# GNN aggregation and MLP, batch norm, then top-two mixture of experts

A Trainium2 kernel in raw Bass, and a series of changes to it. Each change is traced through the code, then its result is given.

The kernel normalises node rows into `xn`, stores them to `xn_dram`, and gathers source rows group by group, 512 edges at a time, into the slots of `rows_all`. For each group ScalarE builds a one-hot matrix over a 64-node window, TensorE multiplies it with the gathered rows into a PSUM bank, and VectorE adds the bank into `agg`; groups that span several windows take extra steps. Inside the same loop TensorE and VectorE run the two-layer MLP on columns of `agg` whose groups are finished, using banks 4 to 6. Batch norm, a residual, a second normalisation and an expert stage with indirect DMA scatter follow. The engines run separate streams that are ordered by counting semaphores such as `slot_free`, `onehot_ready`, `win_mm`, `win_done` and `h_done`.

## The inputs

The reference program's inputs, by name, type and shape:

~~~text
x: float32 [3125, 256]
src: int32 [53125]
dst: int32 [53125]
L0_gnn_eps: float32 [1]
L0_gnn_W1: float32 [256, 512]
L0_gnn_b1: float32 [512]
L0_gnn_W2: float32 [512, 256]
L0_gnn_b2: float32 [256]
L0_gnn_gamma: float32 [256]
L0_gnn_beta: float32 [256]
L0_ffn_Wg: float32 [256, 8]
L0_ffn_bg: float32 [8]
L0_ffn_W1: float32 [8, 256, 1024]
L0_ffn_b1: float32 [8, 1024]
L0_ffn_W2: float32 [8, 1024, 256]
L0_ffn_b2: float32 [8, 256]
~~~

## The kernel

This version passes the check below. Parts that the changes do not touch are left out, as marked.

~~~python
import concourse.bass as bass
from concourse import mybir
from contextlib import ExitStack
def gnn_moe_block(nc, x, src, dst, eps, g_w1, g_b1, g_w2, g_b2, gamma, beta,
                  wg, bg, e_w1, e_b1, e_w2, e_b2, out):
    fp32 = mybir.dt.float32
    i32 = mybir.dt.int32
    ALU = mybir.AluOpType
    ACT = mybir.ActivationFunctionType
    AX = mybir.AxisListType
    N, D = x.shape
    E = src.shape[0]
    NE, _, H = e_w1.shape
    GH = g_w1.shape[1]
    P = 128
    K = D // P
    GM = GH // P
    EM = H // P
    T = -(-N // P)
    NP = T * P
    LAST = N - (T - 1) * P
    CH = 4
    GE = CH * P
    G = -(-E // GE)
    GFULL = E // GE
    GREST = E - GFULL * GE
    W = 64
    SLOTS = 8
    BANKS = 4
    assert G % SLOTS == 0 and G <= P and GREST > 0
    FAR = 8192.0
    PIECE = 5
    NPIECE = T // PIECE
    MC = 256
    MG = -(-N // MC)
    AC = MG * MC
    MLAST = N - (MG - 1) * MC
    IT = G // SLOTS
    assert NP + W <= AC
    RT = 256
    RH = RT // P
    CAP = (-(-N // RT) + 1) * RT
    ROW = D + 4
    META = D
    BIG = 1.0e6
    BN_EPS = 1e-5
    WOPS = 7
    xn_dram = nc.dram_tensor("xn_dram", [NP, D], fp32, kind="Internal").ap()
    slots_dram = nc.dram_tensor("slots_dram", [NE * CAP, ROW], fp32, kind="Internal").ap()
    y_dram = nc.dram_tensor("y_dram", [2 * NP, D], fp32, kind="Internal").ap()
    ctx = ExitStack()
    with ctx:
        def sb(name, shape, dt=fp32):
            return ctx.enter_context(nc.sbuf_tensor(name, shape, dt))
        def sem(name):
            return ctx.enter_context(nc.semaphore(name))
        x_sb = sb("x_sb", [P, T, D])
        xn = sb("xn", [P, T, ROW])
        agg = sb("agg", [P, K, AC])
        ident = sb("ident", [P, P])
        ones = sb("ones", [P, P])
        upper = sb("upper", [P, P])
        iota_w = sb("iota_w", [P, W])
        win_off = sb("win_off", [P, NP // W])
        near_k = sb("near_k", [P, CH])
        reverse = sb("reverse", [G, G])
        rows_all = sb("rows_all", [P, SLOTS, CH * D])
        rows = [rows_all[:, s, :].rearrange("p (c d) -> p c d", d=D) for s in range(SLOTS)]
        onehot = [sb(f"onehot{s}", [P, CH, W]) for s in range(SLOTS)]
        idx = [sb(f"idx{s}", [P, CH], i32) for s in range(SLOTS)]
        src_i = sb("src_i", [G, GE], i32)
        dst_i = sb("dst_i", [G, GE], i32)
        src_f = rows_all[0:G, 0, 0:GE]
        dst_f = rows_all[0:G, 0, GE:2 * GE]
        dst_real = rows_all[0:G, 1, 0:GE]
        dminmax = sb("dminmax", [G, 2])
        dspread = sb("dspread", [G, 2, P])
        wmin = sb("wmin", [P, G])
        span = sb("span", [P, G])
        rem = sb("rem", [P, G])
        steps = sb("steps", [P, G])
        srcT = sb("srcT", [P, G * CH])
        below = sb("below", [P, G * CH])
        tab_step = sb("tab_step", [P, G + 1], i32)
        tab_win = sb("tab_win", [P, G], i32)
        ahead = sb("ahead", [P, G])
        tab_mlp = sb("tab_mlp", [P, IT + 2], i32)
        stats = sb("stats", [P, T, 6])
        mv = sb("mv", [P, T, 2])
        rstd = sb("rstd", [P, T])
        nbias = sb("nbias", [P, T])
        veps = sb("veps", [P, T])
        nmean = sb("nmean", [P, T])
        halves = sb("halves", [P, T])
        xn_flat = xn[:, :, :].rearrange("p t c -> p (t c)")
        gw1 = xn_flat[:, 0:K * GH].rearrange("p (k h) -> p k h", h=GH)
        gw2 = xn_flat[:, K * GH:K * GH + GM * D].rearrange("p (m d) -> p m d", d=D)
        hid = xn_flat[:, K * GH + GM * D:K * GH + GM * D + GM * MC].rearrange("p (m c) -> p m c", c=MC)
        bnst = sb("bnst", [P, K, MG, 6])
        bnmv = sb("bnmv", [P, K, 2])
        bnsc = sb("bnsc", [P, K])
        bnsh = sb("bnsh", [P, K])
        NB = NE * EM + GM + 3 * K
        brows = sb("brows", [NB, P])
        bcol = sb("bcol", [P, NB])
        B_G1, B_G2, B_GA, B_BE = NE * EM, NE * EM + GM, NE * EM + GM + K, NE * EM + GM + 2 * K
        epsb = sb("epsb", [P, 1])
        bgb = sb("bgb", [P, NE])
        b2b = sb("b2b", [P, NE, D])
        wgs = sb("wgs", [P, K, NE])
        xT = [sb(f"xT{b}", [P, K, P]) for b in range(2)]
        lg = sb("lg", [P, T, NE])
        lg2 = sb("lg2", [P, T, NE])
# ... lines 114 to 154 left out
        ps = [ctx.enter_context(nc.psum_tensor(f"ps{b}", [P, 512], fp32)) for b in range(8)]
        l_edges, l_small, l_gw, l_pads = sem("l_edges"), sem("l_small"), sem("l_gw"), sem("l_pads")
        l_x = [sem(f"l_x{q}") for q in range(NPIECE)]
        l_w = [sem(f"l_w{b}") for b in range(2)]
        xn_stored = sem("xn_stored")
        pads_set, x_pad_set, consts, pool_seq, dve_seq, act_seq = (
            sem(n) for n in ("pads_set", "x_pad_set", "consts", "pool_seq", "dve_seq", "act_seq"))
        dst_ready, src_ready, lists_T, table_ready, bias_T, bias_ready = (
            sem(n) for n in ("dst_ready", "src_ready", "lists_T", "table_ready", "bias_T", "bias_ready"))
        mv_ready, rstd_ready, xn_ready, xn_T, agg_set = (
            sem(n) for n in ("mv_ready", "rstd_ready", "xn_ready", "xn_T", "agg_set"))
        slot_free, idx_ready, near_ready, onehot_ready, win_mm, win_done = (
            sem(n) for n in ("slot_free", "idx_ready", "near_ready", "onehot_ready", "win_mm", "win_done"))
        rows_in = [sem(f"rows_in{s}") for s in range(SLOTS)]
        mm1_done, relu_done, mm2_done, h_done, bn_ready, bn_var, bn_rstd = (
            sem(n) for n in ("mm1_done", "relu_done", "mm2_done", "h_done", "bn_ready", "bn_var", "bn_rstd"))
        bn_applied, h_T, res_done, mv2_ready, rstd2_ready, xn2_ready, xn2_T, xT_ready, gate_done = (
            sem(n) for n in ("bn_applied", "h_T", "res_done", "mv2_ready", "rstd2_ready", "xn2_ready", "xn2_T",
                             "xT_ready", "gate_done"))
        diff_ready, exp_ready, mask_ready, rank_mm, route_ready, slots_in, pads_in = (
            sem(n) for n in ("diff_ready", "exp_ready", "mask_ready", "rank_mm", "route_ready", "slots_in", "pads_in"))
        xs_in, xs_T, xsT_ready, meta_ready, e_mm1, gelu_done, e_mm2, expert_done, wsel_ready, y_ready, ybuf_free = (
            sem(n) for n in ("xs_in", "xs_T", "xsT_ready", "meta_ready", "e_mm1", "gelu_done", "e_mm2",
                             "expert_done", "wsel_ready", "y_ready", "ybuf_free"))
        pe_waited = sem("pe_waited")
        pool_waited, shift_ready = sem("pool_waited"), sem("shift_ready")
        y_out, y_seq, bn_chunks = sem("y_out"), sem("y_seq"), sem("bn_chunks")
        y_in = [sem(f"y_in{q}") for q in range(NPIECE)]
        out_ready, out_stored = sem("out_ready"), sem("out_stored")
        block = ctx.enter_context(nc.Block())
        def rows_of(t0, t1):
            return slice(t0 * P, t1 * P)
        def piece_io(eng, sems, load, t0, t1, dram, tile):
            full = min(t1, T - 1)
            a, b = tile[:, t0:full, 0:D], dram[rows_of(t0, full), :].rearrange("(t p) d -> p t d", p=P)
            eng.dma_start(*((a, b) if load else (b, a))).then_inc(sems, 16)
            if t1 == T:
                a, b = tile[0:LAST, T - 1, 0:D], dram[(T - 1) * P:N, :]
                eng.dma_start(*((a, b) if load else (b, a))).then_inc(sems, 16)
        def table(eng, tab, i, lo, hi):
            return eng.value_load(tab[0:1, bass.ds(i, 1)], min_val=lo, max_val=hi)
        MAXSTEP = G * (NP // W + 1) + 1
        MAXTILE = NE * (-(-N // RT)) + 1
        def window(first, step, first_step, most):
            return nc.s_assert_within(first + (step - first_step) * W, 0, most,
                                      skip_runtime_bounds_check_because="a window starts at or before the last node")
        def extra_steps(eng, s0, s1, body):
            with eng.If(s1 > s0 + 1):
                with eng.Fori(s0 + 1, s1) as s:
                    body(s)
            eng.nop()
        def y_pair(t0, t1):
            second = agg[:, :, :].rearrange("p k n -> p (k n)")[:, 0:T * D].rearrange("p (t d) -> p t d", d=D)
            return xn[:, t0:t1, 0:D], second[:, t0:t1, :]
        def copy_xT(act, t):
            act.wait_ge(xn2_T, t + 1)
            if t >= 2:
                act.wait_ge(gate_done, t - 1)
            act.activation(xT[t % 2][:, :, :], ps[4 + t % 2][:, 0:K * P].rearrange("p (k c) -> p k c", c=P), ACT.Copy)\
               .then_inc(xT_ready, 1)
        def complete_columns(eng, i, body):
            n0 = table(eng, tab_mlp, IT + 1 - i, 0, MG)
            n1 = table(eng, tab_mlp, IT - i, 0, MG)
            with eng.If(n1 > n0):
                with eng.Fori(n0, n1) as n:
                    body(n)
            eng.nop()
        def remaining_columns(eng, body):
            n0 = table(eng, tab_mlp, 1, 0, MG)
            with eng.If(n0 < MG - 1):
                with eng.Fori(n0, MG - 1) as n:
                    body(n)
            eng.nop()
        @block.sync
        def _(sp):
            sp.wait_ge(pads_set, 2)
            for i, (lst, dram) in enumerate(((dst_i, dst), (src_i, src))):
                sp.dma_start(lst[0:GFULL, :], dram[0:GFULL * GE].rearrange("(g e) -> g e", e=GE)).then_inc(l_edges, 16)
                sp.dma_start(lst[GFULL:G, 0:GREST], dram[GFULL * GE:E].rearrange("(g e) -> g e", g=1)).then_inc(l_edges, 16)
            for q in range(NPIECE):
                if q == NPIECE - 1:
                    sp.wait_ge(x_pad_set, 1)
                piece_io(sp, l_x[q], True, q * PIECE, (q + 1) * PIECE, x, x_sb)
            sp.dma_start(brows[0:B_G1, :], e_b1.rearrange("e (m p) -> (e m) p", p=P)).then_inc(l_small, 16)
            for at, v in ((B_G1, g_b1), (B_G2, g_b2), (B_GA, gamma), (B_BE, beta)):
                n = v.shape[0] // P
                sp.dma_start(brows[at:at + n, :], v.rearrange("(m p) -> m p", p=P)).then_inc(l_small, 16)
            sp.dma_start(bgb[:, :], bg.rearrange("(a e) -> a e", a=1).broadcast_to((P, NE))).then_inc(l_small, 16)
            sp.dma_start(wgs[:, :, :], wg.rearrange("(k p) e -> p k e", p=P)).then_inc(l_small, 16)
            for q in range(NPIECE):
                sp.wait_ge(xn_ready, (q + 1) * PIECE)
                sp.dma_start(xn_dram[rows_of(q * PIECE, (q + 1) * PIECE), :].rearrange("(t p) d -> p t d", p=P),
                             xn[:, q * PIECE:(q + 1) * PIECE, 0:D]).then_inc(xn_stored, 16)
            sp.wait_ge(xn_T, T)
            sp.wait_ge(xn_stored, 16 * NPIECE)
            sp.dma_start(gw1[:, :, :], g_w1.rearrange("(k p) h -> p k h", p=P)).then_inc(l_gw, 16)
            sp.dma_start(gw2[:, :, :], g_w2.rearrange("(m p) d -> p m d", p=P)).then_inc(l_gw, 16)
            sp.dma_start(b2b[:, :, :].rearrange("p e d -> p (e d)"),
                         e_b2.rearrange("(a e) d -> a (e d)", a=1).broadcast_to((P, NE * D))).then_inc(l_gw, 16)
            sp.wait_ge(route_ready, 1)
            for e in range(NE):
                r = table(sp, tab_pad, e, 0, NE * CAP - RT)
                sp.dma_start(slots_dram[bass.ds(r, RT), :].rearrange("(a p) d -> p a d", p=P),
                             padrow[:, :, :]).then_inc(pads_in, 16)
            sp.wait_ge(slots_in, 16 * 2 * T)
            sp.wait_ge(pads_in, 16 * NE)
            for e in range(NE):
                j0 = table(sp, tab_tile, e, 1, MAXTILE)
                j1 = table(sp, tab_tile, e + 1, 1, MAXTILE)
                with sp.Fori(j0, j1) as j:
                    r = nc.s_assert_within((j - j0) * RT + e * CAP, 0, NE * CAP - RT,
                                           skip_runtime_bounds_check_because="a list has at most CAP rows")
                    sp.wait_ge(xs_T, j)
                    sp.wait_ge(meta_ready, j)
# ... lines 269 to 274 left out
            sp.wait_ge(ybuf_free, jn)
            for q in range(NPIECE):
                t0, t1 = q * PIECE, (q + 1) * PIECE
                ya, yb = y_pair(t0, t1)
# ... lines 279 to 286 left out
            for q in range(NPIECE):
                sp.wait_ge(out_ready, q + 1)
                piece_io(sp, out_stored, False, q * PIECE, (q + 1) * PIECE, out, x_sb)
            sp.wait_ge(out_stored, 16 * (NPIECE + 1))
        @block.gpsimd
        def _(pool):
# ... lines 293 to 322 left out
            def row_scales(t0, t1, ready, count, done):
                pool.wait_ge(ready, count)
                pool.tensor_scalar(veps[:, t0:t1], mv[:, t0:t1, 1], BN_EPS, None, ALU.add).then_inc(pool_seq, 1)
                pool.tensor_scalar(nmean[:, t0:t1], mv[:, t0:t1, 0], -1.0, None, ALU.mult).then_inc(pool_seq, 1)
                pool.wait_ge(pool_seq, seq[0] + 2)
                pool.tensor_tensor(rstd[:, t0:t1], veps[:, t0:t1], halves[:, t0:t1], ALU.pow).then_inc(pool_seq, 1)
                seq[0] += 3
                pool.wait_ge(pool_seq, seq[0])
                pool.tensor_tensor(nbias[:, t0:t1], nmean[:, t0:t1], rstd[:, t0:t1], ALU.mult).then_inc(done, 1)
            seq = [5]
            for q in range(NPIECE):
                row_scales(q * PIECE, (q + 1) * PIECE, mv_ready, (q + 1) * PIECE, rstd_ready)
            pool.wait_ge(xn_stored, 16 * NPIECE)
            with pool.Fori(0, G // SLOTS) as i:
                for s in range(SLOTS):
                    pool.wait_ge(idx_ready, i * SLOTS + s + 1)
                    pool.sem_inc(pool_waited, 1)
                    for c in range(CH):
                        pool.indirect_dma_start(out=rows[s][:, c, :], out_offset=None, in_=xn_dram[:, :],
                                                in_offset=bass.IndirectOffsetOnAxis(ap=idx[s][:, c:c + 1], axis=0))\
                            .then_inc(rows_in[s], 16)
            pool.wait_ge(bn_var, K)
            pool.tensor_scalar(bnsh[:, :], bnmv[:, :, 1], BN_EPS, None, ALU.add).then_inc(pool_seq, 1)
            seq[0] += 1
            pool.wait_ge(pool_seq, seq[0])
# ... lines 348 to 357 left out
            for e in range(NE):
                j0 = table(pool, tab_tile, e, 1, MAXTILE)
                j1 = table(pool, tab_tile, e + 1, 1, MAXTILE)
                with pool.Fori(j0, j1) as j:
                    pool.wait_ge(y_ready, j)
                    pool.sem_inc(pool_waited, 1)
                    for a in range(RH):
                        pool.indirect_dma_start(out=y_dram[:, :], in_=ysb[:, a, :], in_offset=None,
                                                out_offset=bass.IndirectOffsetOnAxis(ap=desti[:, a:a + 1], axis=0),
                                                bounds_check=2 * NP - 1, oob_is_err=False).then_inc(y_out, 16)
                    pool.wait_ge(y_out, j * (16 * RH))
                    pool.sem_inc(ybuf_free, 1)
        @block.scalar
        def _(act):
# ... lines 372 to 375 left out
            def normalise(t, ready, done):
                act.activation(xn[:, t, 0:D], x_sb[:, t, :], ACT.Identity,
                               bias=nbias[:, t:t + 1], scale=rstd[:, t:t + 1]).then_inc(done, 1)
            for q in range(NPIECE):
                act.wait_ge(rstd_ready, q + 1)
                for t in range(q * PIECE, (q + 1) * PIECE):
                    normalise(t, rstd_ready, xn_ready)
            act.wait_ge(table_ready, 1)
            act.wait_ge(consts, 7)
            with act.Fori(0, G // SLOTS) as i:
                for s in range(SLOTS):
                    g = i * SLOTS + s
                    s0 = table(act, tab_step, g, 1, MAXSTEP)
                    s1 = table(act, tab_step, g + 1, 1, MAXSTEP)
                    act.wait_ge(slot_free, g + 1)
                    act.activation(idx[s][:, :], srcT[:, bass.ds(g * CH, CH)], ACT.Copy).then_inc(idx_ready, 1)
                    def one_hot(step, shifts):
                        for c in range(CH):
                            act.activation(onehot[s][:, c, :], iota_w[:, :], ACT.Abs, bias=shifts(c)).then_inc(near_ready, 1)
                        act.wait_ge(near_ready, step * CH)
                        act.activation(onehot[s][:, :, :], onehot[s][:, :, :], ACT.Relu, scale=-1.0, bias=1.0)\
                           .then_inc(onehot_ready, 1)
                    def extra(step):
                        act.wait_ge(win_done, step)
                        k = nc.s_assert_within(step - s0, 0, NP // W - 1,
                                               skip_runtime_bounds_check_because="a span has at most NP / W windows")
                        act.activation(near_k[:, :], below[:, bass.ds(g * CH, CH)], ACT.Identity,
                                       bias=win_off[:, bass.ds(k, 1)]).then_inc(shift_ready, 1)
                        act.wait_ge(shift_ready, step)
                        one_hot(step, lambda c: near_k[:, c:c + 1])
                    act.sem_inc(shift_ready, 1)
                    one_hot(s0, lambda c: below[:, bass.ds(g * CH + c, 1)])
                    extra_steps(act, s0, s1, extra)
            act.wait_ge(bn_ready, 1)
            for q in range(NPIECE):
                for k in range(K):
                    cols = slice(q * PIECE * P, (q + 1) * PIECE * P)
                    act.activation(agg[:, k, cols], agg[:, k, cols], ACT.Identity,
                                   bias=bnsh[:, k:k + 1], scale=bnsc[:, k:k + 1]).then_inc(bn_applied, 1)
            for q in range(NPIECE):
                act.wait_ge(rstd2_ready, q + 1)
                if q == 0:
                    act.wait_ge(xn_T, T)
                for t in range(q * PIECE, (q + 1) * PIECE):
                    normalise(t, rstd2_ready, xn2_ready)
# ... lines 421 to 428 left out
            for e in range(NE):
# ... lines 430 to 437 left out
                with act.Fori(j0, j1) as j:
                    for m in range(EM):
                        act.wait_ge(e_mm1, j * EM + m + 1)
                        act.activation(hT[:, m, :], ps[m % 4][:, 0:RT], ACT.Gelu,
                                       bias=bcol[:, e * EM + m:e * EM + m + 1]).then_inc(gelu_done, 1)
        @block.vector
        def _(dve):
            chain = [0]
            def link(ins):
                chain[0] += 1
                ins.then_inc(dve_seq, 1)
                dve.wait_ge(dve_seq, chain[0])
            dve.memset(x_sb[:, T - 1, :], 0.0).then_inc(x_pad_set, 1)
# ... lines 451 to 462 left out
            def row_stats(q, done):
                for t in range(q * PIECE, (q + 1) * PIECE):
                    ins = dve.bn_stats(stats[:, t, :], x_sb[:, t, :])
                link(ins)
                for t in range(q * PIECE, (q + 1) * PIECE):
                    dve.bn_aggr(mv[:, t, :], stats[:, t, :]).then_inc(done, 1)
            def set_agg(t):
                dve.wait_ge(xn_T, t + 1)
                dve.tensor_scalar(agg[:, :, t * P:(t + 1) * P],
                                  ps[4 + t % 4][:, 0:K * P].rearrange("p (k c) -> p k c", c=P),
                                  self_w[:, 0:1], None, ALU.mult).then_inc(agg_set, 1)
# ... lines 474 to 476 left out
            for q in range(NPIECE):
                dve.wait_ge(l_x[q], 32 if q == NPIECE - 1 else 16)
                row_stats(q, mv_ready)
            dve.wait_ge(lists_T, 3)
# ... lines 481 to 514 left out
            def mlp_out(n, real):
                for m in range(GM):
                    if m % 2 == 0:
                        dve.wait_ge(mm1_done, n * (GM // 2) + m // 2 + 1)
                    dve.tensor_scalar(hid[:, m, :], ps[4 + m // 2][:, m % 2 * MC:(m % 2 + 1) * MC],
                                      bcol[:, B_G1 + m:B_G1 + m + 1], 0.0, ALU.add, ALU.max).then_inc(relu_done, 1)
                dve.wait_ge(mm2_done, n + 1)
                for k in range(K):
                    dve.tensor_scalar(agg[:, k, bass.ds(n * MC, MC)], ps[6][:, k * MC:(k + 1) * MC],
                                      bcol[:, B_G2 + k:B_G2 + k + 1], None, ALU.add).then_inc(h_done, 1)
                for k in range(K):
                    dve.wait_ge(h_done, n * K + K + k + 1)
                    dve.bn_stats(bnst[:, k, bass.ds(n, 1), :].rearrange("p a b -> p (a b)"),
                                 agg[:, k, bass.ds(n * MC, real)]).then_inc(bn_chunks, 1)
            with dve.Fori(0, IT) as i:
                complete_columns(dve, i, lambda n: mlp_out(n, MC))
                for s in range(SLOTS):
                    g = i * SLOTS + s
                    s0 = table(dve, tab_step, g, 1, MAXSTEP)
                    s1 = table(dve, tab_step, g + 1, 1, MAXSTEP)
                    w0 = table(dve, tab_win, g, 0, NP - 1)
                    def add(step):
                        cols = bass.ds(window(w0, step, s0, NP), W)
                        dve.wait_ge(win_mm, step)
                        dve.wait_ge(win_done, step)
                        dve.tensor_tensor(agg[:, :, cols], agg[:, :, cols],
                                          ps[s % BANKS][:, 0:K * W].rearrange("p (k w) -> p k w", w=W), ALU.add)\
                           .then_inc(win_done, 1)
                    add(s0)
                    extra_steps(dve, s0, s1, add)
                    dve.wait_ge(win_done, s1)
                    dve.sem_inc(slot_free, 1)
            remaining_columns(dve, lambda n: mlp_out(n, MC))
            mlp_out(MG - 1, MLAST)
            dve.wait_ge(bn_chunks, K * MG)
            for k in range(K):
                dve.bn_aggr(bnmv[:, k, :], bnst[:, k, :, :].rearrange("p a b -> p (a b)")).then_inc(bn_var, 1)
            dve.wait_ge(bn_rstd, 1)
            link(dve.tensor_tensor(bnsc[:, :], bnsc[:, :], bcol[:, B_GA:B_GA + K], ALU.mult))
            link(dve.tensor_tensor(bnsh[:, :], bnmv[:, :, 0], bnsc[:, :], ALU.mult))
            dve.tensor_tensor(bnsh[:, :], bcol[:, B_BE:B_BE + K], bnsh[:, :], ALU.subtract).then_inc(bn_ready, 1)
            for q in range(NPIECE):
                for t in range(q * PIECE, (q + 1) * PIECE):
                    dve.wait_ge(h_T, t + 1)
                    dve.tensor_tensor(x_sb[:, t, :], x_sb[:, t, :], ps[t % 4][:, 0:D], ALU.add).then_inc(res_done, 1)
                dve.wait_ge(res_done, (q + 1) * PIECE)
                row_stats(q, mv2_ready)
# ... lines 562 to 565 left out
            link(dve.tensor_tensor(lg[:, :, :], ps[7][:, 0:T * NE].rearrange("p (t e) -> p t e", e=NE),
                                   bgb[:, :].unsqueeze(1).broadcast_to(all_e), ALU.add))
            def choose(logits, v, r, m):
                link(dve.tensor_reduce(v[:, :], logits[:, :, :], AX.X, ALU.max))
                link(dve.tensor_tensor(eqs[:, :, :], logits[:, :, :], v[:, :].unsqueeze(2).broadcast_to(all_e), ALU.is_equal))
                link(dve.tensor_tensor(eqs[:, :, :], eqs[:, :, :], rk, ALU.mult))
                link(dve.tensor_reduce(r[:, :], eqs[:, :, :], AX.X, ALU.max))
                link(dve.tensor_tensor(m[:, :, :], rk, r[:, :].unsqueeze(2).broadcast_to(all_e), ALU.is_equal))
# ... lines 574 to 579 left out
            link(dve.tensor_tensor(m2[:, :, :], m2[:, :, :], vd, ALU.mult))
            dve.tensor_tensor(msum[:, :, :], m1[:, :, :], m2[:, :, :], ALU.add).then_inc(mask_ready, 1)
            dve.wait_ge(exp_ready, 1)
            link(dve.tensor_scalar_add(w1v[:, :], ex[:, :], 1.0))
# ... lines 584 to 616 left out
            def take_tile(j, jm):
                dve.wait_ge(xs_T, jm + 1)
                dve.tensor_copy(xsT[:, :, :].rearrange("p k c -> p (k c)"), ps[4][:, :]).then_inc(xsT_ready, 1)
                dve.wait_ge(ybuf_free, j)
                dve.tensor_copy(meta[:, bass.ds(jm % 2, 1), :].rearrange("p o (a c) -> p (o a) c", c=4),
                                xs[:, :, META:META + 4]).then_inc(meta_ready, 1)
            dve.wait_ge(l_gw, 48)
            dve.sem_inc(y_seq, RH)
            dve.sem_inc(wsel_ready, WOPS)
            take_tile(1, 1)
            for e in range(NE):
                j0 = table(dve, tab_tile, e, 1, MAXTILE)
                j1 = table(dve, tab_tile, e + 1, 1, MAXTILE)
                with dve.Fori(j0, j1) as j:
# ... lines 631 to 635 left out
                    dve.wait_ge(wsel_ready, base + 1)
                    dve.tensor_scalar(not1[:, :], is1[:, :], -1.0, 1.0, ALU.mult, ALU.add).then_inc(wsel_ready, 1)
                    dve.tensor_tensor(wa[:, :], is1[:, :], mt[:, :, 0], ALU.mult).then_inc(wsel_ready, 1)
                    dve.wait_ge(wsel_ready, base + 3)
                    dve.tensor_tensor(wsel[:, :], not1[:, :], mt[:, :, 1], ALU.mult).then_inc(wsel_ready, 1)
                    dve.scalar_tensor_tensor(out=dest[:, :], in0=not1[:, :], scalar=float(NP), in1=mt[:, :, 3],
                                             op0=ALU.mult, op1=ALU.add).then_inc(wsel_ready, 1)
                    dve.wait_ge(wsel_ready, base + 5)
                    dve.tensor_tensor(wsel[:, :], wsel[:, :], wa[:, :], ALU.add).then_inc(wsel_ready, 1)
                    dve.tensor_copy(desti[:, :], dest[:, :]).then_inc(wsel_ready, 1)
                    dve.wait_ge(e_mm2, j + 1)
                    for a in range(RH):
                        dve.tensor_tensor(ytmp[:, a, :], ps[5 + a][:, 0:D], b2b[:, e, :], ALU.add).then_inc(y_seq, 1)
                    dve.wait_ge(y_seq, (j + 1) * RH)
                    dve.wait_ge(wsel_ready, (j + 1) * WOPS)
                    for a in range(RH):
                        ins = dve.tensor_scalar(ysb[:, a, :], ytmp[:, a, :], wsel[:, a:a + 1], None, ALU.mult)
                    ins.then_inc(y_ready, 1)
            for q in range(NPIECE):
                t0, t1 = q * PIECE, (q + 1) * PIECE
                dve.wait_ge(y_in[q], 64 if q == NPIECE - 1 else 32)
                for y in y_pair(t0, t1):
                    link(dve.tensor_tensor(x_sb[:, t0:t1, :], x_sb[:, t0:t1, :], y, ALU.add))
                dve.sem_inc(out_ready, 1)
        @block.tensor
        def _(pe):
# ... lines 662 to 665 left out
            for b, lst in ((0, dst_f), (1, src_f)):
                for c in range(CH):
                    ins = pe.transpose(ps[b][:, c * G:(c + 1) * G], lst[:, c * P:(c + 1) * P], ident[0:G, 0:G])
                ins.then_inc(lists_T, 1)
            for k in range(2):
                ins = pe.matmul(ps[2][:, k * P:k * P + G], dspread[:, k, :], ident[0:G, 0:G], start=True, stop=True)
            ins.then_inc(lists_T, 1)
            pe.wait_ge(l_small, 16 * 8)
            pe.transpose(ps[3][:, 0:NB], brows[:, :], ident[0:NB, 0:NB]).then_inc(bias_T, 1)
            def transpose_rows(t, bank, done):
                for k in range(K):
                    ins = pe.transpose(ps[bank][:, k * P:(k + 1) * P], xn[:, t, k * P:(k + 1) * P], ident[:, :])
                ins.then_inc(done, 1)
            for t in range(T):
                pe.wait_ge(xn_ready, t + 1)
                if t >= 4:
                    pe.wait_ge(agg_set, t - 2)
                transpose_rows(t, 4 + t % 4, xn_T)
            def mlp(n):
                for m in range(GM):
                    if m % 2 == 0:
                        pe.wait_ge(relu_done, n * GM + m + 2)
                    for k in range(K):
                        ins = pe.matmul(ps[4 + m // 2][:, m % 2 * MC:(m % 2 + 1) * MC], gw1[:, k, m * P:(m + 1) * P],
                                        agg[:, k, bass.ds(n * MC, MC)], start=(k == 0), stop=(k == K - 1))
                    if m % 2 == 1:
                        ins.then_inc(mm1_done, 1)
                pe.wait_ge(h_done, n * K + K)
                for k in range(K):
                    for m in range(GM):
                        if k == 0:
                            pe.wait_ge(relu_done, n * GM + GM + m + 1)
                        ins = pe.matmul(ps[6][:, k * MC:(k + 1) * MC], gw2[:, m, k * P:(k + 1) * P], hid[:, m, :],
                                        start=(m == 0), stop=(m == GM - 1))
                ins.then_inc(mm2_done, 1)
            pe.wait_ge(table_ready, 1)
            pe.wait_ge(l_gw, 48)
            with pe.Fori(0, IT) as i:
                pe.wait_ge(slot_free, i * SLOTS + SLOTS)
                pe.sem_inc(pe_waited, 1)
                complete_columns(pe, i, mlp)
                for s in range(SLOTS):
                    g = i * SLOTS + s
                    s0 = table(pe, tab_step, g, 1, MAXSTEP)
                    s1 = table(pe, tab_step, g + 1, 1, MAXSTEP)
                    def product(step):
                        pe.wait_ge(onehot_ready, step)
                        for k in range(K):
                            for c in range(CH):
                                ins = pe.matmul(ps[s % BANKS][:, k * W:(k + 1) * W], rows[s][:, c, k * P:(k + 1) * P],
                                                onehot[s][:, c, :], start=(c == 0), stop=(c == CH - 1))
                        ins.then_inc(win_mm, 1)
                    pe.wait_ge(slot_free, g + SLOTS - BANKS + 1)
                    pe.wait_ge(rows_in[s], (i + 1) * (16 * CH))
                    product(s0)
                    extra_steps(pe, s0, s1, product)
            pe.wait_ge(slot_free, SLOTS + G)
            remaining_columns(pe, mlp)
            mlp(MG - 1)
            def gate(t):
                pe.wait_ge(xT_ready, t + 1)
                for k in range(K):
                    ins = pe.matmul(ps[7][:, t * NE:(t + 1) * NE], xT[t % 2][:, k, :], wgs[:, k, :],
                                    start=(k == 0), stop=(k == K - 1))
                ins.then_inc(gate_done, 1)
            for q in range(NPIECE):
                pe.wait_ge(bn_applied, (q + 1) * K)
                for t in range(q * PIECE, (q + 1) * PIECE):
                    if t >= 4:
                        pe.wait_ge(res_done, t - 3)
                    for k in range(K):
                        ins = pe.transpose(ps[t % 4][:, k * P:(k + 1) * P], agg[:, k, t * P:(t + 1) * P], ident[:, :])
                    ins.then_inc(h_T, 1)
            for t in range(T):
                pe.wait_ge(xn2_ready, t + 1)
# ... lines 741 to 751 left out
            def transpose_tile(jm):
                pe.wait_ge(xs_in, jm * 16)
                for a in range(RH):
                    for k in range(K):
                        ins = pe.transpose(ps[4][:, k * RT + a * P:k * RT + (a + 1) * P],
                                           xs[:, a, k * P:(k + 1) * P], ident[:, :])
                ins.then_inc(xs_T, 1)
            pe.wait_ge(route_ready, 1)
            pe.sem_inc(xs_T, 1)
# ... lines 761 to 763 left out
            for e in range(NE):
# ... lines 765 to 768 left out
                with pe.Fori(j0, j1) as j:
                    pe.wait_ge(xsT_ready, j)
                    for m in range(EM):
                        if m >= 4:
                            pe.wait_ge(gelu_done, j * EM + m - 3)
                        for k in range(K):
                            ins = pe.matmul(ps[m % 4][:, 0:RT], w1s[b][:, k, m * P:(m + 1) * P], xsT[:, k, :],
                                            start=(k == 0), stop=(k == K - 1))
                        ins.then_inc(e_mm1, 1)
                    transpose_tile(j + 1)
                    pe.wait_ge(y_seq, j * RH)
                    for m in range(EM):
                        pe.wait_ge(gelu_done, j * EM + m + 1)
                        for a in range(RH):
                            ins = pe.matmul(ps[5 + a][:, 0:D], hT[:, m, a * P:(a + 1) * P], w2s[b][:, m, :],
                                            start=(m == 0), stop=(m == EM - 1))
                    ins.then_inc(e_mm2, 1)
                pe.wait_ge(e_mm2, j1)
                pe.sem_inc(expert_done, 1)
_INS = ['x', 'src', 'dst', 'L0_gnn_eps', 'L0_gnn_W1', 'L0_gnn_b1', 'L0_gnn_W2', 'L0_gnn_b2', 'L0_gnn_gamma',
        'L0_gnn_beta', 'L0_ffn_Wg', 'L0_ffn_bg', 'L0_ffn_W1', 'L0_ffn_b1', 'L0_ffn_W2', 'L0_ffn_b2']
def kernel(**inputs):
# ... lines 791 to 796 left out
    for name in _INS:
        a = np.ascontiguousarray(inputs[name])
        arrays[f"in_{name}"] = a
        args.append(nc.dram_tensor(f"in_{name}", a.shape, mybir.dt.from_np(a.dtype), kind="ExternalInput").ap())
    x = inputs['x']
    args.append(nc.dram_tensor("out_x", x.shape, mybir.dt.from_np(np.dtype('float32')), kind="ExternalOutput").ap())
# ... lines 803 to 806 left out
~~~

## The check

Each version is built for the chip and then run in the instruction-level simulator with its race detector on. The run must end, and the outputs must be finite and agree with the reference within bounds. A version can fail by a data race (a PSUM bank conflict among them), a semaphore race, a deadlock, NaN or inf, wrong values, a read of memory that it has not written, or a refusal by the build. The simulator fills memory that was never written with NaN and refuses most reads of bytes that still belong to an earlier tile.

## Change 1, to the kernel above

~~~diff
--- before.py
+++ after.py
@@ -25,8 +25,7 @@
     GFULL = E // GE
     GREST = E - GFULL * GE
     W = 64
-    SLOTS = 8
-    BANKS = 4
+    SLOTS = 4
     assert G % SLOTS == 0 and G <= P and GREST > 0
     FAR = 8192.0
     PIECE = 5
@@ -66,6 +65,7 @@
         reverse = sb("reverse", [G, G])
         rows_all = sb("rows_all", [P, SLOTS, CH * D])
         rows = [rows_all[:, s, :].rearrange("p (c d) -> p c d", d=D) for s in range(SLOTS)]
+        near = [sb(f"near{s}", [P, CH, W]) for s in range(SLOTS)]
         onehot = [sb(f"onehot{s}", [P, CH, W]) for s in range(SLOTS)]
         idx = [sb(f"idx{s}", [P, CH], i32) for s in range(SLOTS)]
         src_i = sb("src_i", [G, GE], i32)
@@ -92,10 +92,9 @@
         veps = sb("veps", [P, T])
         nmean = sb("nmean", [P, T])
         halves = sb("halves", [P, T])
-        xn_flat = xn[:, :, :].rearrange("p t c -> p (t c)")
-        gw1 = xn_flat[:, 0:K * GH].rearrange("p (k h) -> p k h", h=GH)
-        gw2 = xn_flat[:, K * GH:K * GH + GM * D].rearrange("p (m d) -> p m d", d=D)
-        hid = xn_flat[:, K * GH + GM * D:K * GH + GM * D + GM * MC].rearrange("p (m c) -> p m c", c=MC)
+        gw1 = sb("gw1", [P, K, GH])
+        gw2 = sb("gw2", [P, GM, D])
+        hid = sb("hid", [P, GM, MC])
         bnst = sb("bnst", [P, K, MG, 6])
         bnmv = sb("bnmv", [P, K, 2])
         bnsc = sb("bnsc", [P, K])
@@ -241,14 +240,12 @@
                 sp.dma_start(brows[at:at + n, :], v.rearrange("(m p) -> m p", p=P)).then_inc(l_small, 16)
             sp.dma_start(bgb[:, :], bg.rearrange("(a e) -> a e", a=1).broadcast_to((P, NE))).then_inc(l_small, 16)
             sp.dma_start(wgs[:, :, :], wg.rearrange("(k p) e -> p k e", p=P)).then_inc(l_small, 16)
+            sp.dma_start(gw1[:, :, :], g_w1.rearrange("(k p) h -> p k h", p=P)).then_inc(l_gw, 16)
+            sp.dma_start(gw2[:, :, :], g_w2.rearrange("(m p) d -> p m d", p=P)).then_inc(l_gw, 16)
             for q in range(NPIECE):
                 sp.wait_ge(xn_ready, (q + 1) * PIECE)
                 sp.dma_start(xn_dram[rows_of(q * PIECE, (q + 1) * PIECE), :].rearrange("(t p) d -> p t d", p=P),
                              xn[:, q * PIECE:(q + 1) * PIECE, 0:D]).then_inc(xn_stored, 16)
-            sp.wait_ge(xn_T, T)
-            sp.wait_ge(xn_stored, 16 * NPIECE)
-            sp.dma_start(gw1[:, :, :], g_w1.rearrange("(k p) h -> p k h", p=P)).then_inc(l_gw, 16)
-            sp.dma_start(gw2[:, :, :], g_w2.rearrange("(m p) d -> p m d", p=P)).then_inc(l_gw, 16)
             sp.dma_start(b2b[:, :, :].rearrange("p e d -> p (e d)"),
                          e_b2.rearrange("(a e) d -> a (e d)", a=1).broadcast_to((P, NE * D))).then_inc(l_gw, 16)
             sp.wait_ge(route_ready, 1)
@@ -538,7 +535,7 @@
                         dve.wait_ge(win_mm, step)
                         dve.wait_ge(win_done, step)
                         dve.tensor_tensor(agg[:, :, cols], agg[:, :, cols],
-                                          ps[s % BANKS][:, 0:K * W].rearrange("p (k w) -> p k w", w=W), ALU.add)\
+                                          ps[s][:, 0:K * W].rearrange("p (k w) -> p k w", w=W), ALU.add)\
                            .then_inc(win_done, 1)
                     add(s0)
                     extra_steps(dve, s0, s1, add)
@@ -712,10 +709,9 @@
                         pe.wait_ge(onehot_ready, step)
                         for k in range(K):
                             for c in range(CH):
-                                ins = pe.matmul(ps[s % BANKS][:, k * W:(k + 1) * W], rows[s][:, c, k * P:(k + 1) * P],
+                                ins = pe.matmul(ps[s][:, k * W:(k + 1) * W], rows[s][:, c, k * P:(k + 1) * P],
                                                 onehot[s][:, c, :], start=(c == 0), stop=(c == CH - 1))
                         ins.then_inc(win_mm, 1)
-                    pe.wait_ge(slot_free, g + SLOTS - BANKS + 1)
                     pe.wait_ge(rows_in[s], (i + 1) * (16 * CH))
                     product(s0)
                     extra_steps(pe, s0, s1, product)
~~~

The change halves `SLOTS` to four, drops `BANKS` and the PE's per-group `slot_free` wait, adds unused `near` buffers, and gives `gw1`, `gw2` and `hid` their own memory with earlier weight loads. Two things are to be checked: whether the loop-top `slot_free` wait orders every `ps[s]` rewrite after the `add` that reads it, and whether `normalise` rewrites `xn` only after the `xn_dram` stores have read it.

With `SLOTS = 4` the products use `ps[0]` to `ps[3]`, and `mlp` uses `ps[4 + m // 2]` and `ps[6]`. The closing `pe.wait_ge(slot_free, SLOTS + G)`, after one increment per group, puts the start of `slot_free` at four. At trip `i` the loop-top wait therefore asks for all 4i groups of earlier trips. DVE frees a group only after `dve.wait_ge(win_done, s1)`, when its adds have read the bank. Inside a group, an extra `product(step)` waits on `onehot_ready`, which ACT raises after `act.wait_ge(win_done, step)`, so the preceding `add` is finished. Each rewrite of `ps[s]` follows its reader.

The stores of `xn` raise `xn_stored`, and Pool passes `pool.wait_ge(xn_stored, 16 * NPIECE)` before its first gather. PE awaits the gathers through `rows_in[s]`, DVE awaits PE through `win_mm`, and after its loop DVE raises `bn_ready`. ACT waits for that before the second `normalise`, so the stores have read `xn`. Three loads still bring `l_gw` to 48 before `mlp`.

Verdict: it passes the check.

Result: the version passed the check.

## Change 2, on top of change 1

~~~diff
--- before.py
+++ after.py
@@ -25,7 +25,8 @@
     GFULL = E // GE
     GREST = E - GFULL * GE
     W = 64
-    SLOTS = 4
+    SLOTS = 8
+    BANKS = 4
     assert G % SLOTS == 0 and G <= P and GREST > 0
     FAR = 8192.0
     PIECE = 5
@@ -65,7 +66,7 @@
         reverse = sb("reverse", [G, G])
         rows_all = sb("rows_all", [P, SLOTS, CH * D])
         rows = [rows_all[:, s, :].rearrange("p (c d) -> p c d", d=D) for s in range(SLOTS)]
-        near = [sb(f"near{s}", [P, CH, W]) for s in range(SLOTS)]
+        near = sb("near", [P, CH, W])
         onehot = [sb(f"onehot{s}", [P, CH, W]) for s in range(SLOTS)]
         idx = [sb(f"idx{s}", [P, CH], i32) for s in range(SLOTS)]
         src_i = sb("src_i", [G, GE], i32)
~~~

The change sets `SLOTS` back to eight, defines `BANKS` without using it, and replaces the per-slot `near` buffers with one. Two things are to be checked: whether products into `ps[s]` for slots four to seven stay clear of `mlp` results that `mlp_out` has yet to read, and whether eight-slot `rows_all` fits in SBUF beside the separate `gw1`, `gw2` and `hid`.

With eight slots, `product` for slot 6 writes `ps[6]`. In the same trip, `complete_columns` may run `mlp`, whose second layer also writes `ps[6]`; DVE's `mlp_out` then reads that bank K times, raising `h_done`. After `mlp`, PE goes straight to the slots. Before slot 6 it waits on `rows_in[s]` and `onehot_ready`. ACT's one-hot for g = 8i + 6 waits for `slot_free` of 8i + 7, which with a start of eight counts groups of earlier trips only, and Pool's gather follows ACT's `idx_ready`. Groups of one window skip `extra` and its `win_done` wait.

PE's newest knowledge of DVE is the `relu_done` wait inside `mlp`. It clears `ps[4]` and `ps[5]`, but the reads of `ps[6]` come after those ReLUs. PE's `h_done` wait sits in `mlp`, for the next chunk. Slot 6's matmul can thus write bank 6 while DVE reads it, in the same quadrants, which the Trainium skill's PSUM page calls a collision.

The second place is capacity: `rows_all` doubles and `near` falls to 4 * 64 * 4 = 1 KiB. Neither adds an order.

Verdict: it fails with a data race.

Result: the version failed with a data race.

~~~text
PsumBankConflict: PSUM bank conflict (core 0): PE WRITE(ps6) and the earlier DVE READ(ps6) both use PSUM bank 6, partitions 0-31, and nothing orders them: the earlier instruction is DVE instruction #126 and engine PE is only synchronized with DVE instructions through #124. Two engines may not access one 2048-byte PSUM bank within the same 32-partition quadrant at the same time, reads included and whether or not their bytes overlap (here partitions 0-127 on DVE and 0-127 on PE): the bank is one single-ported RAM per partition and the hardware does not arbitrate. On trn2 the NEFF runs to completion and NRT reports TRAINIUM_NC_ERROR_TYPE_PSUM_COLLISION (NRT_EXEC_COMPLETED_WITH_ERR, code 1004), a colliding read can return corrupted data and a colliding Activation or DVE write is mostly dropped; measured for every pairing of a PE write, an Activation read or write and a DVE read or write in one block, clean across quadrants and across banks. Order the two with a semaphore wait, or put them on different banks. (neuron-cc's scheduler fences such pairs, in a pass concourse does not run; Tile serializes the accesses to each PSUM bank.)
[cut]
~~~

## Change 3, on top of change 1

~~~diff
--- before.py
+++ after.py
@@ -65,7 +65,7 @@
         reverse = sb("reverse", [G, G])
         rows_all = sb("rows_all", [P, SLOTS, CH * D])
         rows = [rows_all[:, s, :].rearrange("p (c d) -> p c d", d=D) for s in range(SLOTS)]
-        near = [sb(f"near{s}", [P, CH, W]) for s in range(SLOTS)]
+        near = sb("near", [P, CH, W])
         onehot = [sb(f"onehot{s}", [P, CH, W]) for s in range(SLOTS)]
         idx = [sb(f"idx{s}", [P, CH], i32) for s in range(SLOTS)]
         src_i = sb("src_i", [G, GE], i32)
@@ -388,9 +388,9 @@
                     act.activation(idx[s][:, :], srcT[:, bass.ds(g * CH, CH)], ACT.Copy).then_inc(idx_ready, 1)
                     def one_hot(step, shifts):
                         for c in range(CH):
-                            act.activation(onehot[s][:, c, :], iota_w[:, :], ACT.Abs, bias=shifts(c)).then_inc(near_ready, 1)
+                            act.activation(near[:, c, :], iota_w[:, :], ACT.Abs, bias=shifts(c)).then_inc(near_ready, 1)
                         act.wait_ge(near_ready, step * CH)
-                        act.activation(onehot[s][:, :, :], onehot[s][:, :, :], ACT.Relu, scale=-1.0, bias=1.0)\
+                        act.activation(onehot[s][:, :, :], near[:, :, :], ACT.Relu, scale=-1.0, bias=1.0)\
                            .then_inc(onehot_ready, 1)
                     def extra(step):
                         act.wait_ge(win_done, step)
~~~

The change replaces the per-slot `near` buffers with one, which `one_hot` fills with distances and then reads to write `onehot[s]`. Two things are to be checked: whether the next group's Abs writes to `near` are ordered after the previous group's Relu has read it, and whether the `near_ready` wait covers all `CH` writes of the step before the Relu reads them.

ACT fills the single `near` with four Abs for group g, then a Relu reads `near` and raises `onehot_ready`. For group g + 1 ACT waits for `slot_free` of g + 2, runs the `idx` copy and starts its Abs writes to `near`. The closing `pe.wait_ge(slot_free, SLOTS + G)` puts the start of `slot_free` at four, so g + 2 covers groups up to g - 3. For group 1 the wait asks for two and is met from the start, with group 0's Relu not covered.

The only counter that the Relu itself raises is `onehot_ready`, and PE is the engine that waits on it in this loop. ACT's own `near_ready` wait comes before the Relu. The Trainium skill's ScalarE page has back-to-back ACTIVATEs overlap, so queue order does not prove completion. The next Abs therefore overwrites `near` unordered against the Relu's read.

The second place holds: each step raises `near_ready` by `CH`, and `act.wait_ge(near_ready, step * CH)` covers all four writes of that step before its Relu. The failing order is the write after the read.

Verdict: it fails with a data race.

Result: the version failed with a data race.

~~~text
RaceCondition: Single-core race (core 0)
WRITE(near) without proper synchronization with prior op READ(near) which is Activation instruction #36, but this WRITE is only synchronized with Activation instructions through #35.
Prior Instruction I-1269 : ACT Activation wait:S[near_ready]>=R[Activation_tmp_1266] out=[dt.float32@onehot0_set:[[256, 128], [1, 256]]] in=[dt.float32@near_set:[[256, 128], [1, 256]], 1, -1, 0] func=ActivationFunctionType.Relu  update:S[onehot_ready]++1
Current Instruction I-1334 : ACT Activation out=[dt.float32@near_set:[[256, 128], [1, 64]]] in=[dt.float32@iota_w_set:[[64, 128], [1, 64]], dt.float32@below_set:R[Activation_tmp_1332][[416, 128], [1, 1]], 1, 0] func=ActivationFunctionType.Abs  update:S[near_ready]++1
~~~
